# A change to a kernel

A Trainium2 kernel in raw Bass. Each change is traced through the code before it is run; then its result is given, and at the end why.

## The inputs

From the reference program:

~~~python
kernel_name = 'mk_seq_postln_d1_jaxref_r8_41ce86'
_drawn_inputs = setup_inputs
def setup_inputs(seed: int=0):
    np.random.seed(seed)
    _w = jnp.asarray
    def _L0_attn_setup():
        import jax, jax.numpy as jnp
        import numpy as np
        HEADS = 16
        DIM_HEAD = 64
        B, T, C = (4, 256, 128)
        def apply_rope(x):
            d = x.shape[-1]
            seq_len = x.shape[1]
            inv_freq = 1.0 / 10000.0 ** (jnp.arange(0, d, 2, dtype=jnp.float32) / d)
            pos = jnp.arange(seq_len, dtype=jnp.float32)
            ang = pos[:, None] * inv_freq[None, :]
            sin = jnp.sin(ang)[None]
            cos = jnp.cos(ang)[None]
            x1, x2 = (x[..., 0::2], x[..., 1::2])
            rot = jnp.stack([x1 * cos - x2 * sin, x1 * sin + x2 * cos], axis=-1)
            return rot.reshape(x.shape)
        key = jax.random.key(seed)
        ks = jax.random.split(key, 6)
        inner = HEADS * DIM_HEAD
        w = 0.02
        return {'x': jax.random.normal(ks[0], (B, T, C), dtype=jnp.float32), 'Wq': jax.random.normal(ks[1], (C, inner), dtype=jnp.float32) * w, 'Wk': jax.random.normal(ks[2], (C, inner), dtype=jnp.float32) * w, 'Wv': jax.random.normal(ks[3], (C, inner), dtype=jnp.float32) * w, 'Wo': jax.random.normal(ks[4], (inner, C), dtype=jnp.float32) * w, 'bo': jnp.zeros((C,), dtype=jnp.float32)}
    _L0_attn_in = _L0_attn_setup()
    def _L0_ffn_setup():
        import jax, jax.numpy as jnp
        import numpy as np
        B, S, H, E, K, I = (4, 256, 128, 8, 2, 512)
        GATE_EPS = 1e-06
        LN_EPS = 1e-05
        key = jax.random.key(seed)
        k0, k1, k2, k3 = jax.random.split(key, 4)
        x = jax.random.normal(k0, (B, S, H), jnp.float32)
        gate_w = jax.random.normal(k1, (E, H), jnp.float32) * np.float32(np.sqrt(2.0 / (H + E)))
        expert_bias = jnp.zeros((E,), jnp.float32)
        w_up = jax.random.normal(k2, (E, I, H), jnp.float32) * np.float32(np.sqrt(2.0 / (H + I)))
        w_down = jax.random.normal(k3, (E, H, I), jnp.float32) * np.float32(np.sqrt(2.0 / (H + I)))
        return {'x': x, 'gate_w': gate_w, 'expert_bias': expert_bias, 'w_up': w_up, 'w_down': w_down}
    _L0_ffn_in = _L0_ffn_setup()
    _d = {'L0_attn_x': _L0_attn_in['x'], 'L0_attn_Wq': _L0_attn_in['Wq'], 'L0_attn_Wk': _L0_attn_in['Wk'], 'L0_attn_Wv': _L0_attn_in['Wv'], 'L0_attn_Wo': _L0_attn_in['Wo'], 'L0_attn_bo': _L0_attn_in['bo'], 'L0_ffn_gate_w': _L0_ffn_in['gate_w'], 'L0_ffn_expert_bias': _L0_ffn_in['expert_bias'], 'L0_ffn_w_up': _L0_ffn_in['w_up'], 'L0_ffn_w_down': _L0_ffn_in['w_down']}
    _x0 = _d['L0_attn_x']
    _d['L0_attn_x'] = jax.random.normal(jax.random.fold_in(jax.random.key(seed), 1), (8, 512, 128), dtype=_x0.dtype)
    del _x0
    return _d
def setup_inputs(seed=0):
    import zlib
    import numpy as np
    out = dict(_drawn_inputs(seed))
    spreads = {'L0_attn_bo': (0.0, 0.1), 'L0_ffn_expert_bias': (0.0, 0.1)}
    factors = {'L0_attn_Wq': 8.0, 'L0_attn_Wk': 8.0}
    for name, (base, spread) in spreads.items():
        noise = np.random.default_rng([zlib.crc32(name.encode()), seed]).standard_normal(out[name].shape)
        drawn = base * np.exp(spread * noise) if base else spread * noise
        out[name] = jnp.asarray(drawn.astype(out[name].dtype))
    for name, factor in factors.items():
        out[name] = (out[name] * factor).astype(out[name].dtype)
    return out
~~~

## The kernel

This version passes the check below. Parts that the changes do not touch are left out, as marked.

~~~python
import concourse.bass as bass
from concourse import mybir
from contextlib import ExitStack
F32 = mybir.dt.float32
F32R = mybir.dt.float32r
ALU = mybir.AluOpType
ACT = mybir.ActivationFunctionType
AX = mybir.AxisListType
P = 128
B, T, C = 8, 512, 128
D = 64
HEADS = 16
PAIRS = HEADS // 2
E, I = 8, 512
QB = T // P
NT = B * QB
IB = I // P
UNITS = B * PAIRS
BLK = 2 * QB
ORDER = [(0, 3), (1, 3), (0, 2), (1, 2), (0, 0), (1, 0), (0, 1), (1, 1)]
GROUPS = [[3], [2, 0], [1]]
FIRST_OF = [0, 2, 6]
DONE_BY = [2, 6, 8]
VS = 4
VBLOCKS = B * PAIRS // VS * QB
K = 2
TILES = (B * T * K + E * (P - 1)) // P + 1
TILES += -TILES % 4
REGION = B * T + P
SPARE = E * REGION
Y0 = TILES * P
XT, GROUP = 16, 4
FRONT = B // 2
KNOWN = B - 2
EARLY = (KNOWN * T * K - E * (P - 1)) // P
EARLY -= EARLY % GROUP
AB_SEGMENTS, LATE_SEGMENTS = 2 * E, 4 * E
COMPLETE = [EARLY + E] * FRONT + [EARLY + 2 * E] * (KNOWN - FRONT) + [TILES - E, TILES]
BIG = 2.0 ** 20
ROW = C + 2
LN_EPS = 1e-5
# ... lines 42 to 65 stand in the diff
NEWTON = 3
NEG = -3.0e38
HUGE = 3.0e38
def build_block(nc, xT_h, x_h, wqk_h, wv_h, wo_h, bo_h, cos_h, sin_h, gate_h, ebias_h, wup_h, wdown_h, xrows, yrows, out_h):
    ctx = ExitStack()
    with ctx:
        def sb(name, shape, dtype=F32):
            return ctx.enter_context(nc.sbuf_tensor(name, shape, dtype))
        def ps(name, shape=(P, 512)):
            return ctx.enter_context(nc.psum_tensor(name, list(shape), F32))
        def sem(name):
            return ctx.enter_context(nc.semaphore(name))
# ... lines 78 to 81 left out
        bo_t = sb("bo_t", [P, C])
        gate_t = sb("gate_t", [P, E])
        ebias_t = sb("ebias_t", [P, E])
# ... lines 85 to 92 stand in the diff
        eps_t, eps_sum, eps_half = (sb(n, [P, 1]) for n in ("eps_t", "eps_sum", "eps_half"))
        warm = sb("warm", [P, 1])
        region = sb("region", [P, E])
        pad_rows = sb("pad_rows", [P, ROW])
        x_acc = sb("x_acc", [P, NT, C])
        x_next = sb("x_next", [P, T])
        x_hi, x_lo = ([sb(f"{n}{i}", [P, T], F32R) for i in range(2)] for n in ("x_hi", "x_lo"))
        wqk = sb("wqk", [P, PAIRS // 2, 2, 4 * P], F32R)
        wv_parts = sb("wv_parts", [P, 2, PAIRS * P], F32R)
        wo = [sb(f"wo{i}", [P, C]) for i in range(2)]
# ... lines 103 to 108 left out
        q_cos, q_rot, k_cos, k_rot = (shared[:, 2 * QB * VS * P + PAIRS * P + i * T:2 * QB * VS * P + PAIRS * P + i * T + T] for i in range(4))
# ... lines 110 to 119 left out
        mv = sb("mv", [P, QB, 2])
        rstd, var_eps, root_t = (sb(n, [P, QB]) for n in ("rstd", "var_eps", "root_t"))
# ... lines 122 to 134 left out
        pay = [sb(f"pay{i}", [P, QB, K, ROW]) for i in range(2)]
# ... lines 136 to 138 left out
        offset = sb("offset", [P, E])
        sums = [sb(f"sums{i}", [P, LATE_SEGMENTS + LATE_SEGMENTS + 1]) for i in range(2)]
        starts = sb("starts", [P, LATE_SEGMENTS + 1])
        starts_ab = sb("starts_ab", [P, AB_SEGMENTS + 1])
        first_row = sb("first_row", [P, LATE_SEGMENTS])
        base = sb("base", [P, LATE_SEGMENTS + 2])
        delta, past = (sb(n, [P, LATE_SEGMENTS + 1]) for n in ("delta", "past"))
        places = sb("places", [P, 2])
        table_e = sb("table_e", [2, TILES], I32)
        table_r = sb("table_r", [2, TILES], I32)
        tile_expert, tile_row = table_e[0:1, :], table_r[1:2, :]
        pad_at = sb("pad_at", [1, E], I32)
        wdown = sb("wdown", [P, E * IB, C])
        xt = [sb(f"xt{i}", [P, ROW])[:, :] for i in range(8)]
        xt += [t[:, i * ROW:i * ROW + ROW] for t, n in ((cos_t, 3), (sin_t, 3), (qT[1], 2)) for i in range(n)]
        xT = [sb(f"xT{i}", [P, P]) for i in range(4)]
        w_tile = [sb(f"w_tile{i}", [P, I]) for i in range(2)] + [qT[0], kT[0]]
# ... lines 156 to 163 stand in the diff
        sd2 = sb("sd2", [P, 2, NT])
        rstd2 = sb("rstd2", [P, 2, NT])
        shift2 = sb("shift2", [P, 2, NT])
        SB = [ps(f"SB{i}") for i in range(4)]
        TB = ps("TB", (P, 2, 512))
        AB = ps("AB")
# ... lines 170 to 176 stand in the diff
        wv_high, wv_split = sem("wv_high"), sem("wv_split")
        wqk_in = [sem(f"wqk_in{i}") for i in range(PAIRS // 2)]
# ... lines 179 to 181 left out
        pool_set = sem("pool_set")
# ... lines 183 to 190 left out
        y_read = sem("y_read")
# ... lines 192 to 200 left out
        refined, x1_ready = sem("refined"), sem("x1_ready")
        pay_copied, x1_kept = sem("pay_copied"), sem("x1_kept")
# ... lines 203 to 206 left out
        rows_sent = [sem(f"rows_sent{i}") for i in range(3)]
        pad_set, pads_ready, pads_sent = sem("pad_set"), sem("pads_ready"), sem("pads_sent")
        spare_sent = sem("spare_sent")
        tables_ready = sem("tables_ready")
        steps_set = sem("steps_set")
# ... lines 212 to 218 stand in the diff
        down_done, y_ready = sem("down_done"), sem("y_ready")
        y_turn = sem("y_turn")
        ys_sent = [sem(f"ys_sent{i}") for i in range(XT)]
        y_in = [sem(f"y_in{i}") for i in range(B)]
        y_summed = sem("y_summed")
        summed, spaced = sem("summed"), sem("spaced")
        counted = sem("counted")
        gathered1, gathered2 = sem("gathered1"), sem("gathered2")
# ... lines 227 to 233 stand in the diff
        def y_buf(b):
            flat = PT[b // 4][:, :, :, :].rearrange("p h b q -> p (h b q)")
            n = QB * K * C
            return flat[:, (b % 4) * n:(b % 4 + 1) * n].rearrange("p (t c) -> p t c", t=QB)
        block = ctx.enter_context(nc.Block())
        def wait(eng, semaphore, count):
            if not isinstance(count, int) or count > 0:
                eng.wait_ge(semaphore, count)
# ... lines 242 to 246 left out
        def tiles(eng, emit, late=None):
            for t in range(TILES):
                if t == EARLY and late is not None:
                    late()
                emit(t, t % XT, t == 0, t == TILES - 1)
        def values(engine, table, at, n, limit):
            return nc.values_load_multi_w_load_instructions(table[0:1, bass.ds(at, n)], engines=[engine], min_val=0, max_val=limit)[1]
# ... lines 254 to 260 stand in the diff
        def prefix(engine, done, n, dst):
# ... lines 262 to 268 left out
        def _(sp):
            def attention_loads(u, p, n, batch, first, last):
# ... lines 271 to 278 left out
                if n == 0 and not last_batch(batch):
                    wait(sp, x_high, batch)
                    wait(sp, x_split, batch)
                    if batch == 1:
                        sp.wait_ge(v_proj, 3 * QB)
                    sp.dma_start(x_next[:, :], xT_h[:, bass.ds(batch * T + T, T)]).then_inc(x_next_in, 16)
                wait(sp, y_done, u - 1)
                sp.dma_start(wo[p][:, :], wo_h[bass.ds((u % PAIRS) * P, P), :]).then_inc(wo_in[p], 16)
# ... lines 287 to 289 left out
                    load_x(batch + 1)
                if 1 <= u < 1 + E:
# ... lines 292 to 298 stand in the diff
                    if 0 in UP_AT[u]:
                        sp.wait_ge(pv_done, UNITS - VS)
                    if 4 in UP_AT[u]:
                        sp.wait_ge(wv_split, 2)
                    if 6 in UP_AT[u]:
                        sp.wait_ge(q_ready, UNITS)
# ... lines 305 to 310 left out
            def load_x(b):
                rows = x_h.rearrange("(t p) c -> p t c", p=P)
                sp.dma_start(x_acc[:, b * QB:b * QB + QB, :], rows[:, b * QB:b * QB + QB, :]).then_inc(x_in, 16)
            def load_up(e):
                sp.dma_start(wup[:, e * I:e * I + I], wup_h[:, e * I:e * I + I]).then_inc(w_in, 16)
            def copy_rows(b):
                sp.wait_ge(x1_ready, (QB + 1) * (b + 1))
                sp.dma_start(pay[b % 2][:, :, 1, 0:C], pay[b % 2][:, :, 0, 0:C]).then_inc(pay_copied, 16)
                sp.dma_start(x_acc[:, b * QB:b * QB + QB, :], pay[b % 2][:, :, 0, 0:C]).then_inc(x1_kept, 16)
            attention_units(attention_loads)
            for i in range(2):
                sp.wait_ge(rows_sent[i], 16 * QB * K * KNOWN // 2)
            sp.wait_ge(spare_sent, 16)
            sp.wait_ge(tables_ready, 1)
            def load_y(b):
                for s in range(XT):
                    sp.wait_ge(ys_sent[s], 16 * ((COMPLETE[b] - s + XT - 1) // XT))
                y_v = yrows[Y0:Y0 + B * T * K, :].rearrange("(t p k) c -> p t (k c)", p=P, k=K)
                sp.dma_start(y_buf(b), y_v[:, QB * b:QB * b + QB, :]).then_inc(y_in[b], 16)
            def send_pad(e):
                if e % GROUP == 0:
                    sp.wait_ge(pads_ready, 1)
                    pads[:] = values(mybir.EngineType.SP, pad_at, e, GROUP, SPARE)
                sp.dma_start(xrows[bass.ds(pads[e % GROUP], P), :], pad_rows[:, :]).then_inc(pads_sent, 16)
            pads = [None] * GROUP
            def last_rows():
                sp.wait_ge(rows_sent[2], 16 * QB * K * (B - KNOWN))
                sp.wait_ge(pads_sent, 16 * E)
                sp.wait_ge(tables_ready, 2)
            def tile_loads(t, s, first, last):
                if t == LAST_COPY:
                    copy_rows(B - 1)
                if t in LAST_PADS:
                    send_pad(LAST_PADS.index(t))
                if t == 8:
                    sp.wait_ge(scored, BLK * UNITS)
                    sp.wait_ge(k_read, UNITS)
                    sp.wait_ge(k_mul, UNITS)
# ... lines 349 to 364 stand in the diff
        def _(pool):
            nc.gpsimd.memset(ident[:, :], 0.0).then_inc(pool_set, 1)
# ... lines 367 to 381 stand in the diff
                                    base=0, pattern=[[-1, P]], channel_multiplier=1).then_inc(pool_set, 1)
            nc.gpsimd.affine_select(out=causal[:, T - P:T], in_=causal[:, T - P:T], compare_op=ALU.is_ge, fill=NEG,
                                    base=0, pattern=[[-1, P]], channel_multiplier=1).then_inc(pool_set, 1)
            pool.wait_ge(consts_in, 16 * 5)
            def rotate_q(u, p):
                pool.wait_ge(q_read, u + 1)
                nc.gpsimd.tensor_tensor(q_rot, q_rot, sin_t[:, :], ALU.mult).then_inc(q_mul, 1)
                wait(pool, scored, BLK * (u - 1))
                pool.wait_ge(q_mul, u + 1)
                nc.gpsimd.tensor_tensor(qT[p][:, :], q_cos, q_rot, ALU.add).then_inc(q_ready, 1)
            def rotate_k(u, p):
                pool.wait_ge(k_read, u + 1)
                nc.gpsimd.tensor_tensor(k_rot, k_rot, sin_t[:, :], ALU.mult).then_inc(k_mul, 1)
# ... lines 395 to 397 left out
            def split_weights(i):
# ... lines 399 to 401 left out
                nc.gpsimd.tensor_tensor(wqk[:, i, 1, :], w_stage[i][:, :], wqk[:, i, 0, :], ALU.subtract).then_inc(w_split, 1)
            def split_values(i):
# ... lines 404 to 407 left out
                nc.gpsimd.tensor_tensor(wv_parts[:, 1, half], wv[:, half], wv_parts[:, 0, half], ALU.subtract).then_inc(wv_split, 1)
            def norm_tile(b, i):
                if i == 0:
                    pool.wait_ge(refined, NEWTON * 3 * (b + 1))
                    wait(pool, rows_sent[b % 2], 16 * QB * K * (b // 2))
# ... lines 413 to 419 stand in the diff
                name_rows(b)
            def rows_ready(b):
                pool.wait_ge(routed, ROUTE * b + SLOTS)
                pool.wait_ge(pay_copied, 16 * (b + 1))
            def send_row(b, choice):
                i, k = choice // K, choice % K
                nc.gpsimd.indirect_dma_start(
                    out=xrows, out_offset=bass.IndirectOffsetOnAxis(ap=slot[b % 2][:, k, i:i + 1], axis=0),
                    in_=pay[b % 2][:, i, k, :], in_offset=None).then_inc(sent(b), 16)
            def split_x(batch, u):
                pool.wait_ge(x_high, batch + 1)
                nc.gpsimd.tensor_tensor(x_lo[(batch + 1) % 2][:, :], x_next[:, :], x_hi[(batch + 1) % 2][:, :],
                                        ALU.subtract).then_inc(x_split, 1)
# ... lines 433 to 443 left out
            def done(ins):
                steps[0] += 1
                ins.then_inc(counted, 1)
                pool.wait_ge(counted, steps[0])
# ... lines 448 to 452 left out
            def count_front():
                pool.wait_ge(routed, ROUTE * FRONT)
                done(nc.gpsimd.memset(sums[0][:, 0:ZERO + 1], 0.0))
                done(nc.gpsimd.memset(sums[1][:, 0:ZERO + 1], 0.0))
                done(nc.gpsimd.memset(base[:, 0:1], 0.0))
                done(nc.gpsimd.memset(base[:, LATE_SEGMENTS + 1:LATE_SEGMENTS + 2], BIG))
                whole(begun, 1.0)
            def count_full():
                pool.wait_ge(routed, ROUTE * KNOWN)
                whole(full, -1.0)
                done(nc.gpsimd.tensor_tensor(held[:, :], begun[:, :], full[:, :], ALU.subtract))
# ... lines 464 to 475 left out
            def attention(u, p, n, batch, first, last):
# ... lines 477 to 499 left out
                if 2 <= u < 2 + PAIRS // 2:
                    pool.wait_ge(q_ready, u + 3)
# ... lines 502 to 513 stand in the diff
            rows_ready(B - 2)
            u = UNITS - 1
            for choice, (step, count) in enumerate((
                    (maxed, BLK * u), (maxed, BLK * UNITS), (exped, BLK * UNITS), (pt_ready, 3 * u + 3), (pv_done, UNITS),
# ... lines 518 to 552 stand in the diff
                nc.gpsimd.tensor_tensor(f_acc[:, QB * b:QB * b + QB, :], y[:, :, 0:C], y[:, :, C:K * C],
                                        ALU.add).then_inc(y_summed, 1)
# ... lines 555 to 566 stand in the diff
        def _(pe):
            def project(bank, n, which, batch):
                at = (n % 2) * 2 * P + which * P
# ... lines 570 to 787 left out
            def route_last(t):
                b = B - 1
                if t == LAST_TURN:
                    transpose_x1(b, None)
                if t == LAST_LOGITS:
                    logits(b, None)
                if t == LAST_RANK:
                    pe.wait_ge(routed, ROUTE * b + LOGITS_READ)
                    rank(b, None)
                if t == LAST_TABLE + 6:
                    turn_places(1, route_bank(b))
            def ffn(t, s, first, last):
# ... lines 800 to 806 stand in the diff
# ... lines 807 to 816 left out
        def _(act):
# ... lines 818 to 894 left out
            def ffn(t, s, first, last):
# ... lines 896 to 903 left out
                if t == LAST_PICK + 1:
# ... lines 905 to 937 stand in the diff
            def done(ins):
                steps[0] += 1
                ins.then_inc(chain, 1)
                dve.wait_ge(chain, steps[0])
            swap = [i ^ 1 for i in range(32)]
            def rope_q(u):
                dve.wait_ge(q_proj, u + 1)
                wait(dve, q_ready, u)
# ... lines 946 to 961 left out
            def mask_max(u, j):
                h, qb = ORDER[j]
                group = [qb in members for members in GROUPS].index(True)
                n, at = (qb + 1) * P, 3 * P * GROUPS[group].index(qb)
# ... lines 966 to 970 left out
            def scale_y(u, p):
# ... lines 972 to 978 left out
                for h in range(2):
                    if h == 1:
                        dve.wait_ge(y_read, 2 * u + 1)
                    for i in range(QB):
                        tile = x_tile(u // PAIRS, i)
                        last = nc.vector.scalar_tensor_tensor(
# ... lines 985 to 1117 left out
            def find_places(of, limit, n, col):
                done(nc.vector.tensor_tensor(delta[:, 0:n], base[:, 1:n + 1], base[:, 0:n], ALU.subtract))
                done(nc.vector.tensor_scalar(past[:, 0:n], of[:, 0:n], col[:, :], None, ALU.is_le))
                nc.vector.tensor_tensor_reduce(out=delta[:, 0:n], in0=past[:, 0:n], in1=delta[:, 0:n], scale=1.0, scalar=0.0,
                                               op0=ALU.mult, op1=ALU.add, accum_out=places[:, 1:2])
                done(nc.vector.tensor_tensor_reduce(out=past[:, 0:n], in0=past[:, 0:n], in1=expert_step[:, 0:n], scale=1.0,
                                                    scalar=0.0, op0=ALU.mult, op1=ALU.add, accum_out=places[:, 0:1]))
                nc.vector.tensor_scalar(places[:, 1:2], places[:, 1:2], row_col[:, :], float(limit), ALU.add,
                                        ALU.min).then_inc(places_ready, 1)
# ... lines 1127 to 1156 left out
            def final_table(step):
# ... lines 1158 to 1165 left out
                    done(nc.vector.tensor_scalar(lengths(3), lengths(3), 0.0, None, ALU.max))
                if step == 2:
                    prefix(nc.vector, done, LATE_SEGMENTS, starts)
                if step == 3:
                    done(nc.vector.scalar_tensor_tensor(out=base[:, 1:LATE_SEGMENTS + 1], in0=starts[:, 0:LATE_SEGMENTS],
                                                        scalar=float(-P), in1=first_row[:, :], op0=ALU.mult, op1=ALU.add))
                if step == 4:
                    find_places(starts, SPARE, LATE_SEGMENTS + 1, late_col)
                if step == 8:
                    write_tables(1, route_bank(B - 1), slice(EARLY, TILES))
            def attention(u, p, n, batch, first, last):
                if first:
# ... lines 1178 to 1183 left out
                    dve.wait_ge(pool_set, POOL_SET)
# ... lines 1185 to 1225 left out
            def take_expert(t, e):
                wait(dve, up_done, t - AHEAD + 1)
                nc.vector.tensor_copy(w_tile[t % AHEAD][:, :], wup[:, bass.ds(e * I, I)]).then_inc(w_ready, 1)
            next_experts = []
            def route_last(t):
                b = B - 1
                if t == 0:
                    scale_y(UNITS - 1, 1)
                    normalize(b)
                if t in LAST_BEFORE:
                    count_late(LAST_BEFORE.index(t))
                if t == LAST_SEED:
                    seed_root(b)
                    refine_root(b, 0)
# ... lines 1240 to 1245 stand in the diff
                    read_logits(b)
                    shift_logits(b)
                if t == LAST_PICK + 1:
                    mark_first(b)
# ... lines 1250 to 1256 stand in the diff
                if t == LAST_PLACE:
# ... lines 1258 to 1273 stand in the diff
                    dve.wait_ge(w_in, 16 * 2 * E)
# ... lines 1275 to 1278 left out
                if t + AHEAD < TILES:
                    if t % GROUP == 0:
                        next_experts[:] = experts(t + AHEAD, GROUP)
# ... lines 1282 to 1289 stand in the diff
                dve.wait_ge(gathered1, b + 1)
# ... lines 1291 to 1302 stand in the diff
                last.then_inc(added, 1)
            def stats_half(b):
                dve.wait_ge(added, b + 1)
                for i in range(QB * b, QB * b + QB):
                    last = nc.vector.bn_stats(st2[:, 1, i, :], f_acc[:, i, :])
                last.then_inc(gathered2, 1)
                dve.wait_ge(gathered2, b + 1)
# ... lines 1310 to 1337 stand in the diff
    ang = (np.arange(T, dtype=np.float32)[None, :] * inv_freq[:, None]).astype(np.float32)
# ... lines 1339 to 1342 left out
def kernel(**inputs):
# ... lines 1344 to 1350 left out
    arrays = {
# ... lines 1352 to 1362 left out
        "wdown": a["ffn_w_down"].reshape(E, C, IB, P).transpose(3, 0, 2, 1).reshape(P, E * IB, C),
    }
    arrays = {f"in_{k}": np.ascontiguousarray(v) for k, v in arrays.items()}
    nc = bacc.Bacc("TRN2", target_bir_lowering=False, num_devices=1)
    args = [nc.dram_tensor(k, v.shape, mybir.dt.from_np(v.dtype), kind="ExternalInput").ap() for k, v in arrays.items()]
    args.append(nc.dram_tensor("xrows", (SPARE + P, ROW), F32, kind="Internal").ap())
    args.append(nc.dram_tensor("yrows", (Y0 + B * T * K, C), F32, kind="Internal").ap())
    out = nc.dram_tensor("out_0", (B * T, C), F32, kind="ExternalOutput").ap()
    build_block(nc, *args, out)
    r = run_bass_kernel_spmd(nc, [arrays], core_ids=[0])
    return r.results[0]["out_0"].reshape(B, T, C)
~~~

## The check

Each version is built for the chip and then run in the instruction-level simulator with its race detector on. The run must end, and the outputs must be finite and agree with the reference within bounds. A version can fail by a data race, a semaphore race, a deadlock, NaN or inf, wrong values, a read of memory that it has not written, or a refusal by the build. The simulator fills memory that was never written with NaN and refuses most reads of bytes that still belong to an earlier tile. The race detector takes semaphore waits and drains, with what follows from them, as order. Queue order serves between TensorE's matmuls and transposes, except in the row-tile case below; on another engine it does not order a compute instruction's write after an earlier compute instruction's read, whatever the distance. It also counts as data races, when nothing orders them, two engines on one PSUM bank and 32-partition quadrant, reads included; two matmuls from different row tiles of one tiling mode into one bank and quadrant; and two Pool instructions in which different Q7 cores both read or both write the same 16 partitions, the cores being counted from each operand's start partition. A wait on an engine's compute instruction covers its earlier compute instructions. Most reads of SBUF or PSUM bytes last written under another tensor's name are refused, padding included.

## Change 1, to the kernel above

~~~diff
--- before.py
+++ after.py
@@ -42,24 +42,25 @@
 SEED, LOGITS_READ, SHIFTED, CHOSEN, RANKS_READ, SLOTS, ROUTE = 5, 6, 8, 19, 24, 32, 32
 HIGH_AT, SPLIT_AT = 1, 3
 STATS_AT, NORM_AT, TURN_AT, LOGITS_AT, PICK_AT, CHOOSE_AT, PLACE_AT = 1, 2, 3, 4, 5, 6, 7
-FRONT_AT, FULL_AT, SUMS_AT, EARLY_AT = (FRONT + 1) * PAIRS, UNITS - 6, UNITS - 5, UNITS - 2
+FRONT_AT, FULL_AT, SUMS_AT, EARLY_AT = (FRONT + 1) * PAIRS, UNITS - 4, UNITS - 3, UNITS - 2
 BIAS_AT = 3
 UP_AT = {58: (4,), 59: (5,), 60: (0, 1), 61: (2, 3), 62: (6, 7)}
-POOL_SET = 12
+POOL_SET = 11
 MAGIC = 1.5 * 2.0 ** 23
 STEPS_AT, STEPS_SET = 12, 4 + 2 * 4 + 1
 COUNTED_FRONT, COUNTED = 8, 8 + 9 + 4 + 5
 I32 = mybir.dt.int32
 BF16 = mybir.dt.bfloat16
-LAST_SEED, LAST_NORM, LAST_TURN, LAST_LOGITS, LAST_PICK, LAST_CHOOSE, LAST_RANK, LAST_PLACE, LAST_TABLE = 1, 2, 6, 7, 8, 11, 13, 15, 17
-LAST_COPY, LAST_BEFORE = 24, (3, 5, 6, 10)
-LAST_SENDS = (15, 16, 17, 18, 19, 20, 21, 22)
-LAST_PADS = (32, 33, 34, 35, 36, 37, 38, 39)
-META = 10
-SUM_AT = {0: 56, 1: 58, 2: 60, 3: 62, 4: 66, 5: 68}
-STATS2_AT = {0: 57, 1: 59, 2: 61, 3: 63, 4: 67, 5: 69}
-INSIDE = len(STATS2_AT)
-LATE_STATS_AT, SUM_ROOT_AT = {2: 6, 5: 7}, {3: 6, 6: 7}
+LAST_SEED, LAST_NORM, LAST_TURN, LAST_LOGITS, LAST_PICK, LAST_CHOOSE, LAST_RANK, LAST_PLACE, LAST_TABLE = 1, 3, 5, 6, 7, 10, 11, 14, 15
+LAST_COPY, LAST_BEFORE = 20, (5, 6, 9, 11)
+LAST_SENDS = (14, 15, 16, 17, 18, 19, 20, 21)
+LAST_PADS = (25, 26, 27, 28, 29, 30, 31, 32)
+LOAD_AT = {0: 63, 1: 64, 2: 65, 3: 66, 4: 71, 5: 71}
+SUM_AT = {0: 56, 1: 58, 2: 60, 3: 62}
+STATS2_AT = {0: 57, 1: 59, 2: 61, 3: 63}
+ROOT_AT, ROOT_REST_AT = 64, 65
+ADD_AT = {0: 66, 1: 67, 2: 68, 3: 68}
+HALF_AT = {0: 69, 1: 70, 2: 71, 3: 71}
 AHEAD = GROUP
 GATE_EPS = 1e-6
 ROOT_SEED = float(0x5F3759DF)
@@ -85,8 +86,7 @@
         order = sb("order", [P, E])
         before_t = sb("before_t", [P, P], BF16)
         ones_t = sb("ones_t", [P, P], BF16)
-        row_id = sb("row_id", [P, NT, K])
-        pad_id = sb("pad_id", [P, TILES])
+        row_id = sb("row_id", [P, NT, K], I32)
         tile_col, late_col, row_col = (sb(n, [P, 1]) for n in ("tile_col", "late_col", "row_col"))
         region_late = sb("region_late", [P, E])
         expert_step = sb("expert_step", [P, LATE_SEGMENTS + 1])
@@ -156,8 +156,8 @@
         hT = [sb(f"hT{i}", [P, I]) for i in range(2)] + [x_next]
         w_stage = [w_tile[0], w_tile[1], hT[0], hT[1]]
         ys = [sb(f"ys{i}", [P, C])[:, :] for i in range(4)] + [t[:, i * C:i * C + C] for t in (OT[0], OT[1], kT[1]) for i in range(4)]
-        y_row = sb("y_row", [P, XT], I32)
-        y_weight = sb("y_weight", [P, XT])
+        row_bits = sb("row_bits", [P, FRONT * QB], I32)
+        root_f = sb("root_f", [P, FRONT * QB])
         f_acc = Pr_all[:, :, :].rearrange("p b (n c) -> p (b n) c", c=C)
         st2 = sb("st2", [P, 2, NT, 6])
         mv2 = sb("mv2", [P, 2, NT, 2])
@@ -170,7 +170,7 @@
         OB = ps("OB")
         def v_bank(block):
             return [SB[3][:, :], TB[:, 0, :], TB[:, 1, :], OB[:, :]][block]
-        XB, HB, FB = [AB[:, 0:P], TB[:, 1, 0:P]], [SB[0], SB[1], SB[3]], [OB[:, 0:C], TB[:, 0, 0:C]]
+        XB, HB, FB = [AB[:, 0:P], TB[:, 1, 0:P]], SB[0:3], [OB[:, 0:C], TB[:, 0, 0:C]]
         consts_in = sem("consts_in")
         x_in = sem("x_in")
         x0_in, wv_in, x_next_in = sem("x0_in"), sem("wv_in"), sem("x_next_in")
@@ -212,7 +212,6 @@
         places_ready, places_turned = sem("places_ready"), sem("places_turned")
         w_in = sem("w_in")
         xt_in = [sem(f"xt_in{i}") for i in range(XT)]
-        meta_taken, row_taken = sem("meta_taken"), sem("row_taken")
         x_tr, xT_ready = sem("x_tr"), sem("xT_ready")
         up_done, gelu_done = sem("up_done"), sem("gelu_done")
         w_ready = sem("w_ready")
@@ -227,7 +226,7 @@
         var1, var2, root1, root2 = (sem(n) for n in ("var1", "var2", "root1", "root2"))
         inverted1, inverted2 = sem("inverted1"), sem("inverted2")
         added, factors_ready, normed2 = sem("added"), sem("factors_ready"), sem("normed2")
-        last_normed = sem("last_normed")
+        last_normed, end_normed = sem("last_normed"), sem("end_normed")
         out_sent = sem("out_sent")
         def x_tile(b, i):
             return x_acc[:, bass.ds(b * QB + i, 1), :].rearrange("p a c -> p (a c)")
@@ -254,7 +253,7 @@
         def sent(b):
             return rows_sent[2] if b >= KNOWN else rows_sent[b % 2]
         def route_bank(b):
-            return SB[2] if b == B - 1 else AB
+            return SB[3] if b == B - 1 else AB
         ZERO = LATE_SEGMENTS
         def lengths(i):
             return sums[0][:, ZERO + 1 + E * i:ZERO + 1 + E * i + E]
@@ -292,7 +291,7 @@
                     e = u - 1
                     sp.dma_start(wdown[:, e * IB:e * IB + IB, :], wdown_h[:, e * IB:e * IB + IB, :]).then_inc(w_in, 16)
                 if u == 1:
-                    sp.wait_ge(pad_set, 1)
+                    sp.wait_ge(pad_set, 2)
                     sp.dma_start(xrows[SPARE:SPARE + P, :], pad_rows[:, :]).then_inc(spare_sent, 16)
                 if u in UP_AT:
                     sp.wait_ge(maxed, BLK * u + DONE_BY[0])
@@ -349,16 +348,21 @@
                 if t % GROUP == 0:
                     rows[:] = values(mybir.EngineType.SP, tile_row, t, GROUP, SPARE)
                 wait(sp, x_tr, t - XT + 1)
-                wait(sp, meta_taken, t - XT + 1)
+                wait(sp, ys_sent[s], 16 * (t // XT))
                 sp.dma_start(xt[s], xrows[bass.ds(rows[t % GROUP], P), :]).then_inc(xt_in[s], 16)
+                for b, at in LOAD_AT.items():
+                    if t == at:
+                        load_y(b)
             rows = [None] * GROUP
             tiles(sp, tile_loads, last_rows)
-            for b in range(B):
+            for b in range(KNOWN, B):
                 load_y(b)
             out_v = out_h.rearrange("(t p) c -> p t c", p=P)
             for b in range(B):
                 sp.wait_ge(normed2, b + 1)
                 sp.wait_ge(last_normed, b + 1)
+                if b == B - 1:
+                    sp.wait_ge(end_normed, 1)
                 sp.dma_start(out_v[:, QB * b:QB * b + QB, :], f_acc[:, QB * b:QB * b + QB, :]).then_inc(out_sent, 16)
             sp.wait_ge(out_sent, 16 * B)
         @block.gpsimd
@@ -367,15 +371,16 @@
             nc.gpsimd.memset(causal[:, :], 0.0).then_inc(pool_set, 1)
             nc.gpsimd.iota(order[:, :], pattern=[[-1, E]], base=E, channel_multiplier=0,
                            allow_small_or_imprecise_dtypes=True).then_inc(pool_set, 1)
-            nc.gpsimd.memset(pad_rows[:, :], 0.0).then_inc(pad_set, 1)
+            nc.gpsimd.memset(pad_rows[:, 0:C + 1], 0.0).then_inc(pad_set, 1)
+            nc.gpsimd.iota(pad_rows[:, C + 1:C + 2].bitcast(I32), pattern=[[0, 1]], base=0, channel_multiplier=1).then_inc(pad_set, 1)
             nc.gpsimd.memset(before_t[:, :], 1.0).then_inc(pool_set, 1)
             nc.gpsimd.memset(ones_t[:, :], 1.0).then_inc(pool_set, 1)
             for dst, pattern, first, step in (
-                    (row_id[:, :, :], [[K * P, NT], [1, K]], Y0, K), (pad_id[:, :], [[P, TILES]], 0, 1),
+                    (row_id[:, :, :], [[K * P, NT], [1, K]], Y0, K),
                     (next_row, [[REGION, E]], 0, 0), (region[:, :], [[REGION, E]], 0, 0)):
                 nc.gpsimd.iota(dst, pattern=pattern, base=first, channel_multiplier=step,
                                allow_small_or_imprecise_dtypes=True).then_inc(pool_set, 1)
-            pool.wait_ge(pool_set, 9)
+            pool.wait_ge(pool_set, 8)
             nc.gpsimd.affine_select(out=before_t[:, :], in_=before_t[:, :], compare_op=ALU.is_gt, fill=0.0,
                                     base=0, pattern=[[1, P]], channel_multiplier=-1).then_inc(pool_set, 1)
             nc.gpsimd.affine_select(out=ident[:, :], in_=ident[:, :], compare_op=ALU.not_equal, fill=1.0,
@@ -413,7 +418,7 @@
                 nc.gpsimd.tensor_scalar(pay[b % 2][:, i, 0, 0:C], x_acc[:, b * QB + i, :], mv[:, i, 0:1], rstd[:, i:i + 1],
                                         ALU.subtract, ALU.mult).then_inc(x1_ready, 1)
             def name_rows(b):
-                nc.gpsimd.tensor_copy(pay[b % 2][:, :, :, C + 1], row_id[:, b * QB:b * QB + QB, :]).then_inc(x1_ready, 1)
+                nc.gpsimd.tensor_copy(pay[b % 2][:, :, :, C + 1].bitcast(I32), row_id[:, b * QB:b * QB + QB, :]).then_inc(x1_ready, 1)
             def norm_x1(b):
                 for i in range(QB):
                     norm_tile(b, i)
@@ -502,12 +507,6 @@
                     split_weights(u - 2)
                 if 2 + PAIRS // 2 <= u < 4 + PAIRS // 2:
                     split_values(u - 2 - PAIRS // 2)
-            def take_meta(t):
-                s = t % XT
-                wait(pool, ys_sent[s], 16 * (t // XT))
-                pool.wait_ge(xt_in[s], 16 * (t // XT + 1))
-                nc.gpsimd.tensor_scalar(y_row[:, s:s + 1], xt[s][:, C + 1:C + 2], pad_id[:, t:t + 1], None, ALU.max).then_inc(row_taken, 1)
-                nc.gpsimd.tensor_copy(y_weight[:, s:s + 1], xt[s][:, C:C + 1]).then_inc(meta_taken, 1)
             rotate_q(0, 0)
             rotate_q(1, 1)
             attention_units(attention)
@@ -518,35 +517,23 @@
                     (y_done, UNITS), (y_read, 2 * UNITS), (xT_ready, 2))):
                 pool.wait_ge(step, count)
                 send_row(B - 2, choice)
-                if choice == QB * K - 2:
-                    take_meta(0)
-                    take_meta(1)
-            for t in range(2, META):
-                take_meta(t)
             def send_y(t, s, first, last):
                 pool.wait_ge(y_ready, t + 1)
-                pool.wait_ge(row_taken, t + 1)
                 pool.sem_inc(y_turn, 1)
                 nc.gpsimd.indirect_dma_start(
-                    out=yrows, out_offset=bass.IndirectOffsetOnAxis(ap=y_row[:, s:s + 1], axis=0),
+                    out=yrows, out_offset=bass.IndirectOffsetOnAxis(ap=xt[s][:, C + 1:C + 2].bitcast(I32), axis=0),
                     in_=ys[s], in_offset=None).then_inc(ys_sent[s], 16)
-                if t + META < TILES:
-                    take_meta(t + META)
-                route_last(t)
-            def route_last(t):
-                b = B - 1
-                if t in (LAST_NORM, LAST_NORM + 1):
-                    i = 2 * (t - LAST_NORM)
-                    norm_tile(b, i)
-                    norm_tile(b, i + 1)
-                if t == LAST_NORM + 1:
-                    name_rows(b)
+                space()
                 if t in LAST_SENDS:
                     if t == LAST_SENDS[0]:
-                        rows_ready(b)
-                    send_row(b, LAST_SENDS.index(t))
-                    nc.gpsimd.memset(k_rot[:, 0:2 * C], 0.0).then_inc(spaced, 1)
-                    pool.wait_ge(spaced, LAST_SENDS.index(t) + 1)
+                        rows_ready(B - 1)
+                    send_row(B - 1, LAST_SENDS.index(t))
+                    space()
+            spaces = [0]
+            def space():
+                wait(pool, spaced, spaces[0])
+                nc.gpsimd.memset(k_rot[:, 0:2 * C], 0.0).then_inc(spaced, 1)
+                spaces[0] += 1
             def sum_choices(b):
                 y = y_buf(b)
                 pool.wait_ge(y_in[b], 16)
@@ -555,12 +542,12 @@
             tiles(pool, send_y)
             def norm_last(b):
                 i = QB * b + QB - 1
-                pool.wait_ge(factors_ready, b + 1)
+                pool.wait_ge(factors_ready, max(b - FRONT + 2, 1))
                 nc.gpsimd.tensor_scalar(f_acc[:, i, :], f_acc[:, i, :], mv2[:, 1, i, 0:1], rstd2[:, 1, i:i + 1],
                                         ALU.subtract, ALU.mult).then_inc(last_normed, 1)
-            sum_choices(B - 2)
+            sum_choices(KNOWN)
             for b in range(B):
-                if b == 2:
+                if b == FRONT:
                     sum_choices(B - 1)
                 norm_last(b)
         @block.tensor
@@ -800,7 +787,7 @@
                 e = None if first else expert(t - 1)
                 if t + 1 < TILES:
                     if t + 1 == 2:
-                        pe.wait_ge(y_read, 2 * UNITS)
+                        pe.wait_ge(y_read, 2 * UNITS - 1)
                     up(t + 1)
                 if t + 3 < TILES:
                     transpose_x(t + 3)
@@ -905,33 +892,39 @@
                     exp_logits(B - 1)
                     nc.scalar.activation(warm[:, :], eps_t[:, :], ACT.Gelu)
             def weight_y(t):
-                act.wait_ge(meta_taken, t + 1)
                 act.wait_ge(down_done, t + 1)
-                nc.scalar.activation(ys[t % XT], FB[t % 2], ACT.Copy, scale=y_weight[:, t % XT:t % XT + 1]).then_inc(y_ready, 1)
+                nc.scalar.activation(ys[t % XT], FB[t % 2], ACT.Copy, scale=xt[t % XT][:, C:C + 1]).then_inc(y_ready, 1)
             tiles(act, ffn)
             weight_y(TILES - 1)
             def root_sum(first, end):
                 of = slice(QB * first, QB * end)
                 act.wait_ge(var1, end)
                 nc.scalar.activation(sd2[:, 0, of], mv2[:, 0, of, 1], ACT.Sqrt, bias=eps_sum[:, 0:1], scale=4.0).then_inc(root1, 1)
-            def root_half(b):
-                of = slice(QB * b, QB * b + QB)
-                act.wait_ge(var2, b + 1)
+            def root_half(first, end):
+                of = slice(QB * first, QB * end)
+                act.wait_ge(var2, end)
                 nc.scalar.activation(sd2[:, 1, of], mv2[:, 1, of, 1], ACT.Sqrt, bias=eps_half[:, 0:1]).then_inc(root2, 1)
-            def norm2_of(b):
-                act.wait_ge(factors_ready, b + 1)
-                for i in range(QB * b, QB * b + QB - 1):
+            def norm2_of(b, n):
+                act.wait_ge(factors_ready, max(b - FRONT + 2, 1))
+                for i in range(QB * b, QB * b + n):
                     last = nc.scalar.activation(f_acc[:, i, :], f_acc[:, i, :], ACT.Identity,
                                                 bias=shift2[:, 1, i:i + 1], scale=rstd2[:, 1, i:i + 1])
                 last.then_inc(normed2, 1)
-            root_sum(0, INSIDE)
-            for k in range(B + 1):
-                if k in SUM_ROOT_AT:
-                    root_sum(SUM_ROOT_AT[k], SUM_ROOT_AT[k] + 1)
-                if k >= 1:
-                    norm2_of(k - 1)
-                if k < B:
-                    root_half(k)
+            root_half(0, FRONT)
+            norm2_of(0, QB - 1)
+            root_sum(FRONT, KNOWN)
+            for b in range(1, FRONT):
+                norm2_of(b, QB - 1)
+            for b in range(FRONT, KNOWN):
+                root_half(b, b + 1)
+            root_sum(KNOWN, KNOWN + 1)
+            for b in range(FRONT, KNOWN):
+                norm2_of(b, QB - 1)
+            root_sum(B - 1, B)
+            root_half(KNOWN, KNOWN + 1)
+            norm2_of(KNOWN, QB - 1)
+            root_half(B - 1, B)
+            norm2_of(B - 1, QB - 2)
         @block.vector
         def _(dve):
             steps = [0]
@@ -1240,6 +1233,8 @@
                 if t == LAST_SEED + 1:
                     refine_root(b, 1)
                     refine_root(b, 2)
+                if t == LAST_NORM:
+                    norm_rows(b)
                 if t == LAST_TURN + 1:
                     copy_x1T(b)
                 if t == LAST_PICK:
@@ -1250,7 +1245,7 @@
                 if t == LAST_CHOOSE:
                     drop_first(b)
                     mark_second(b)
-                if t == LAST_CHOOSE + 2:
+                if t == LAST_CHOOSE + 1:
                     choose(b)
                 if t == LAST_PLACE - 1:
                     read_ranks(b)
@@ -1258,16 +1253,45 @@
                     place_rows(b)
                 if LAST_TABLE <= t < LAST_TABLE + 9:
                     final_table(t - LAST_TABLE)
-                for b, at in SUM_AT.items():
-                    if t == at:
-                        dve.wait_ge(y_in[b], 16)
-                        y = y_buf(b)
-                        nc.vector.tensor_tensor(f_acc[:, QB * b:QB * b + QB, :], y[:, :, 0:C], y[:, :, C:K * C],
-                                                ALU.add).then_inc(summed, 1)
-                for b, at in STATS2_AT.items():
-                    if t == at:
-                        dve.wait_ge(summed, b + 1)
+                for b in range(FRONT):
+                    if t == SUM_AT[b]:
+                        sum_two(b)
+                    if t == STATS2_AT[b]:
                         stats_sum(b)
+                if t == ROOT_AT:
+                    seed_front()
+                if t == ROOT_REST_AT:
+                    refine_front(2)
+                for b in range(FRONT):
+                    if t == ADD_AT[b]:
+                        add_x1(b)
+                    if t == HALF_AT[b]:
+                        stats_half(b)
+            def norm_rows(b):
+                dve.wait_ge(refined, NEWTON * 3 * (b + 1))
+                dve.wait_ge(rows_sent[b % 2], 16 * QB * K * (b // 2))
+                for i in range(QB):
+                    nc.vector.tensor_scalar(pay[b % 2][:, i, 0, 0:C], x_acc[:, b * QB + i, :], mv[:, i, 0:1], rstd[:, i:i + 1],
+                                            ALU.subtract, ALU.mult).then_inc(x1_ready, 1)
+                nc.vector.tensor_copy(pay[b % 2][:, :, :, C + 1].bitcast(I32), row_id[:, b * QB:b * QB + QB, :]).then_inc(x1_ready, 1)
+            def sum_two(b):
+                dve.wait_ge(y_in[b], 16)
+                y = y_buf(b)
+                nc.vector.tensor_tensor(f_acc[:, QB * b:QB * b + QB, :], y[:, :, 0:C], y[:, :, C:K * C], ALU.add).then_inc(summed, 1)
+            front = slice(0, FRONT * QB)
+            def seed_front():
+                dve.wait_ge(var1, FRONT)
+                done(nc.vector.tensor_scalar(sd2[:, 0, front], mv2[:, 0, front, 1], 4.0, 4 * LN_EPS, ALU.mult, ALU.add))
+                done(nc.vector.tensor_scalar(row_bits[:, :], sd2[:, 0, front].bitcast(I32), 1, None, ALU.arith_shift_right))
+                done(nc.vector.tensor_scalar(rstd2[:, 0, front].bitcast(I32), row_bits[:, :], -1.0, ROOT_SEED, ALU.mult, ALU.add))
+                refine_front(1)
+            def refine_front(n):
+                for i in range(n):
+                    root = rstd2[:, 0, front]
+                    done(nc.vector.tensor_tensor(root_f[:, :], root, root, ALU.mult))
+                    done(nc.vector.scalar_tensor_tensor(out=root_f[:, :], in0=root_f[:, :], scalar=-0.5, in1=sd2[:, 0, front],
+                                                        op0=ALU.mult, op1=ALU.mult))
+                    done(nc.vector.scalar_tensor_tensor(out=root, in0=root_f[:, :], scalar=1.5, in1=root, op0=ALU.add, op1=ALU.mult))
             def ffn(t, s, first, last):
                 if first:
                     dve.wait_ge(tables_ready, 1)
@@ -1282,8 +1306,10 @@
                     take_expert(t + AHEAD, next_experts[t % GROUP])
                 route_last(t)
             def stats_sum(b):
-                if b >= INSIDE:
-                    dve.wait_ge(y_summed, b - INSIDE + 1)
+                if b >= KNOWN:
+                    dve.wait_ge(y_summed, b - KNOWN + 1)
+                else:
+                    dve.wait_ge(summed, b + 1)
                 for i in range(QB * b, QB * b + QB):
                     last = nc.vector.bn_stats(st2[:, 0, i, :], f_acc[:, i, :])
                 last.then_inc(gathered1, 1)
@@ -1291,12 +1317,9 @@
                 for i in range(QB * b, QB * b + QB):
                     last = nc.vector.bn_aggr(mv2[:, 0, i, :], st2[:, 0, i, :])
                 last.then_inc(var1, 1)
-            tiles(dve, ffn)
-            def invert_sum(n, first, end):
-                of = slice(QB * first, QB * end)
-                dve.wait_ge(root1, n)
-                nc.vector.reciprocal(rstd2[:, 0, of], sd2[:, 0, of]).then_inc(inverted1, 1)
             def add_x1(b):
+                if b == 0:
+                    dve.wait_ge(x1_kept, 16 * B)
                 for i in range(QB * b, QB * b + QB):
                     last = nc.vector.scalar_tensor_tensor(out=f_acc[:, i, :], in0=f_acc[:, i, :], scalar=rstd2[:, 0, i:i + 1],
                                                           in1=x_acc[:, i, :], op0=ALU.mult, op1=ALU.add)
@@ -1310,28 +1333,44 @@
                 for i in range(QB * b, QB * b + QB):
                     last = nc.vector.bn_aggr(mv2[:, 1, i, :], st2[:, 1, i, :])
                 last.then_inc(var2, 1)
-            def factors(b):
-                of = slice(QB * b, QB * b + QB)
-                dve.wait_ge(root2, b + 1)
+            tiles(dve, ffn)
+            def invert_sum(n, first, end):
+                of = slice(QB * first, QB * end)
+                dve.wait_ge(root1, n)
+                nc.vector.reciprocal(rstd2[:, 0, of], sd2[:, 0, of]).then_inc(inverted1, 1)
+                dve.wait_ge(inverted1, n)
+            def factors(n, first, end):
+                of = slice(QB * first, QB * end)
+                dve.wait_ge(root2, n)
                 nc.vector.reciprocal(rstd2[:, 1, of], sd2[:, 1, of]).then_inc(inverted2, 1)
-                dve.wait_ge(inverted2, b + 1)
+                dve.wait_ge(inverted2, n)
                 nc.vector.scalar_tensor_tensor(out=shift2[:, 1, of], in0=mv2[:, 1, of, 0], scalar=-1.0,
                                                in1=rstd2[:, 1, of], op0=ALU.mult, op1=ALU.mult).then_inc(factors_ready, 1)
-            dve.wait_ge(x1_kept, 16 * B)
-            invert_sum(1, 0, INSIDE)
-            dve.wait_ge(inverted1, 1)
-            for k in range(B + 1):
-                if k in LATE_STATS_AT:
-                    stats_sum(LATE_STATS_AT[k])
-                if INSIDE <= k < B:
-                    invert_sum(k - INSIDE + 2, k, k + 1)
-                    dve.wait_ge(inverted1, k - INSIDE + 2)
-                if k < B:
-                    add_x1(k)
-                if k >= 1:
-                    factors(k - 1)
-                if k < B:
-                    stats_half(k)
+            for b in range(FRONT, KNOWN):
+                sum_two(b)
+                stats_sum(b)
+                if b == FRONT:
+                    factors(1, 0, FRONT)
+            invert_sum(1, FRONT, KNOWN)
+            for b in range(FRONT, KNOWN):
+                add_x1(b)
+                stats_half(b)
+            stats_sum(KNOWN)
+            factors(2, FRONT, FRONT + 1)
+            factors(3, FRONT + 1, KNOWN)
+            invert_sum(2, KNOWN, KNOWN + 1)
+            add_x1(KNOWN)
+            stats_sum(B - 1)
+            stats_half(KNOWN)
+            invert_sum(3, B - 1, B)
+            add_x1(B - 1)
+            factors(4, KNOWN, KNOWN + 1)
+            stats_half(B - 1)
+            factors(5, B - 1, B)
+            i = NT - 2
+            dve.wait_ge(factors_ready, 5)
+            nc.vector.tensor_scalar(f_acc[:, i, :], f_acc[:, i, :], mv2[:, 1, i, 0:1], rstd2[:, 1, i:i + 1], ALU.subtract,
+                                    ALU.mult).then_inc(end_normed, 1)
 def rope_tables():
     import numpy as np
     inv_freq = (np.float32(1.0) / np.float32(10000.0) ** (np.arange(0, D, 2, dtype=np.float32) / np.float32(D))).astype(np.float32)
~~~

### Trace

1. Hunks in order.
- Constants: later FULL_AT/SUMS_AT, `POOL_SET = 11`, mostly earlier LAST_* steps, new LOAD_AT, ROOT_AT, ADD_AT, HALF_AT.
- `row_id` becomes I32 and `pad_id` goes. `y_row`/`y_weight` go; `row_bits`/`root_f` arrive.
- `HB` becomes SB0..2, and the last batch's `route_bank` becomes SB3.
- `meta_taken`/`row_taken` go; `end_normed` arrives.
- SP: `pad_set` count 2, `ys_sent` wait before xt loads, `load_y(0..5)` inside the tile loop.
- Pool: integer row ids, pad ids by iota, `take_meta` removed, offsets read from `xt[s]`, `space()` after each send, last-batch norm moved away.
- PE: `y_read` wait reduced by one.
- ACT: scale read from `xt`, new tail order.
- DVE: `norm_rows`, `seed_front`, in-loop adds and stats, new tail.

2. Constants. TILES = (8192+1016)//128+1 = 72. EARLY = 5128//128 = 40. COMPLETE = 48 four times, 56 twice, 64, 72. `pool_set` has five sets plus three iotas = 8, matching `pool.wait_ge(pool_set, 8)`. The old pair was 9 and 12, so three selects follow and 11 is right. `pad_set` gets two increments, matching 2.

3. Do the xt, ys and offset bytes still have order? For t=16, s=0, SP waits `ys_sent[0]` >= 16, so tile 0's scatter has finished reading ys[0] and the offset column. That send followed `y_ready`, so the ACT scale read is also over. ACT writes ys[0] for t=16 after `down_done` 17, which follows the load of xt tile 16 and therefore that same `ys_sent` wait. The Pool offset read for t follows `y_ready` t+1, ACT, PE and `xt_in`. The removed meta waits are replaced by this chain.

4. Integer payloads. `pay[..., C + 1].bitcast(I32)` is written from I32 `row_id` by Pool, and by DVE for batch 7. Values are below 2^24, where the fp32 datapath is exact. The DMAs copy bits, and `copy_rows` moves only 0:C. `pad_rows` column C+1 holds p.

5. Pad destinations. Formerly `max` with `pad_id[t]` gave each tile its own rows t*128+p. Now every pad row j names yrows row j. Within one tile pads are a run starting at j=0, or all 128 rows of the spare block, so each DMA names each row once. Across tiles, partial tiles and spare tiles all write rows 0..127. The real routing gives 64 full tiles' worth plus about half a tile per expert, so a few spare tiles are likely and neighbouring sends hit the same rows. Does anything order send t after send t-1? `pool.wait_ge(y_ready, t + 1)` and `space()` do not wait for `ys_sent`; only the slot wait sixteen tiles later does. The Trainium skill's DMA page says two DMAs on one queue are not ordered in their writes. Values are harmless, since no `load_y` reads rows below Y0. As physical accesses these are unordered writes. Whether the detector resolves scattered rows, or orders one Pool queue, is not shown. The earlier code overlapped `load_y` with later scatters, so whole-tensor treatment is excluded. This stays open.

6. `x1_ready` now has two incrementers. DVE's increments for batch 7 follow DVE's routing of batch 6, which needed Pool's 35, so counts 36..40 come only after Pool's. `norm_rows` waits `refined` 72 and `rows_sent[1]` 384 = 16·8·3, the sends of batches 1, 3, 5. The `x1_kept` DMA of batch 5 also reads pay[1]. The printed Pool path had no explicit wait on it either, and the deciding lines may be among those left out; DVE does wait `w_in` 256 at the start. Open but weak.

7. PSUM banks. up(2) now writes SB2 after `y_read` 127, where it wrote SB3 after 128. This fits head 0's y in SB2 and head 1's in SB3; the defining lines are left out. The last batch's routing uses SB3 from PE t=5, after DVE's `norm_rows`, which follows `scale_y(UNITS - 1, 1)` in the chain. HB no longer names SB3, so up and routing stay apart.

8. Could the earlier schedule deadlock? At SP t=25, `pads_ready` may be missing. Tiles 0..24 are loaded, so PE runs ffn(21) with `turn_places`, and up(23) in ffn(22); DVE t=23 needs `up_done` 24 and is met. Pool t=14 waits `pay_copied` 128, issued at SP t=20, which needs only early tiles. PE rank t=11 against DVE choose t=11 keeps the old 13/13 relation. Nothing cyclic appears.

9. In-loop y. `load_y(0)` at SP t=63 waits for tiles 0..47, and that step's slot needs tile 47. DVE at t=56 waits `y_in[0]`, which does not depend on DVE's later steps. The pairs 58/64, 60/65 and 62/66 need tiles 48, 49, 50. `load_y(4)` and `load_y(5)` at 71 need 56 tiles, and slot 71 needs tile 55. No cycle. y_buf uses separate slices.

10. `space()` writes k_rot from t=0. The list before it waits `maxed` BLK*UNITS, so the last k rotation's reads are over. The loads of experts 6 and 7 wait on `q_ready`, which suggests wup ends at q_rot; the alias lines are left out. Successive memsets are ordered by `wait(pool, spaced, spaces[0])`.

11. `seed_front`: x = 4var+4eps, the shift and seed in integer form, then three Newton steps root·(1.5-0.5·x·root²). Each is closed by `done`. Algebra agrees with 1/sqrt, and `add_x1(0)` at 66 comes after 65.

12. Tail counts. `factors` 1..5 cover batches 0-3, 4, 5, 6, 7, and max(b-2, 1) gives 1,1,1,1,2,3,4,5. `root2` takes 1..5 with `var2` 4..8; `root1` 1..3 with `var1` 6, 7, 8. ACT `root_sum(4,6)` precedes DVE `invert_sum(1)`. `root_sum(6,7)` needs `stats_sum(6)`, which needs `y_summed` 1. Pool's second sum follows `norm_last(0..3)`, needing only factor 1. `factors(4)` needs `root_half(6,7)`, with `var2` 7 given before it. All resolve.

13. Output. Batch 7 tiles 28 and 29 go to ACT, 30 to DVE, 31 to Pool, and SP waits `normed2`, `last_normed` and `end_normed`. No tile is missed.

14. Weighing. Semaphore counts, values and slot reuse hold. The riskiest new access is the shared pad rows of yrows, which no wait orders between neighbouring scatters; the result is never read, so values survive, and only a detector resolving scattered rows would stop it. Second is `norm_rows` over pay[1]. The forecast is a pass, with a data race as the alternative.

Verdict before the run: it passes the check (chance of passing: 64 in 100).

### Result

The version failed with a data race.

~~~text
RaceCondition: Single-core race (core 0)
WRITE(yrows) without proper synchronization with prior op WRITE(yrows) that updates ys_sent12 to 64, but this WRITE only waited on ys_sent12 >= 48. Both are SDMA packets (numbered per (queue, engine) ring, over the whole run, in the order their producers registered them): prior is packet #124 on SWDGE queue 0 (qPoolDynamic) engine 7; current is packet #125 on SWDGE queue 0 (qPoolDynamic) engine 0: different SDMA engines of one queue, and nothing but a waited semaphore orders packets across engines. Remedy: wait the earlier DMA's semaphore before issuing the later one, or keep every packet of o [cut]
Prior Instruction I-3162 :  PL DMACopy out=[dt.float32@yrows_set:[[128, 17408], [1, 128]]] in=[dt.float32@kT1_set:[[512, 128], [1, 128]], dt.int32@sin_t_set+259:[[512, 128], [1, 1]], R[Pool_last_index_3160]] queue=qPoolDynamic mode=Copy oob_is_err=True cce_op=AluOpType.bypass single_packet=False ant_dge_precooked=False  update:S[ys_sent12]+=16
Current Instruction I-3169 :  PL DMACopy out=[dt.float32@yrows_set:[[128, 17408], [1, 128]]] in=[dt.float32@kT1_set+128:[[512, 128], [1, 128]], dt.int32@sin_t_set+389:[[512, 128], [1, 1]], R[Pool_last_index_3167]] queue=qPoolDynamic mode=Copy oob_is_err=True cce_op=AluOpType.bypass single_packet=False ant_dge_precooked=False  update:S[ys_sent13]+=16
~~~

## Trying a fix

Step 5 found this. `ys_sent12` at 64 is tile 60 and 48 is its slot wait; `ys_sent13` is tile 61, on engine 0 against engine 7. Both name yrows rows from `pad_rows`, so `send_y` must wait for the preceding scatter, which covers partial and spare tiles alike.

~~~diff
--- before.py
+++ after.py
@@ -520,4 +520,5 @@
             def send_y(t, s, first, last):
                 pool.wait_ge(y_ready, t + 1)
+                wait(pool, ys_sent[(t - 1) % XT], 16 * ((t - 1) // XT + 1))
                 pool.sem_inc(y_turn, 1)
                 nc.gpsimd.indirect_dma_start(
~~~

Before tile 61 the wait is `ys_sent[12]` >= 64, the full count of tile 60; each send now follows all earlier ones by the chain. At t=0 the count is 0 and the helper emits nothing. The awaited DMA is always issued earlier by Pool, so no cycle arises. No tile or memory is added. The remaining risk is a fault in the tail, after tile 61, that the first one hid. Chance of passing: 80 in 100.

The patched version passed the check.

The pass confirms that tile scatters with no wait between them were the whole fault the check met; the patched version was not run on a chip. The wait cures it but adds more order than needed: full tiles, whose rows are unique, now wait too, so the overlap of neighbouring scatters is given up. Giving each tile its own pad rows again, as `pad_id` did, would mend it elsewhere.

## Why change 1 failed

Two DMAs that may write the same bytes are not ordered by sharing a queue. The message says so for packets across engines, and the DMA page agrees. Before the change `pad_id[:, t:t + 1], None, ALU.max` gave the pads of each tile rows of their own, and real rows have unique ids from `Y0`. On a chip the overlap would hurt nothing: `load_y` starts at `Y0`, so those bytes are never read.

The trace in hindsight. The forecast was wrong. Step 5 found the pair, neighbouring scatters onto shared pad rows, and noted that `space()` does not wait for `ys_sent`. It then left the matter open over "Whether the detector resolves scattered rows, or orders one Pool queue", and step 14 turned that doubt into a pass.

Both halves could be answered before the run. The kernel before the change already issued tile scatters with no `ys_sent` wait between neighbours and passed, with pads kept apart only by `pad_id`, so the checker evidently worked below the level of the whole tensor. Queue order was already denied by the DMA page that the step itself cited, and the check accepts semaphore waits and drains as order. Step 14's "the result is never read, so values survive" is true but answers wrong values, not a data race.

The second suspicion, step 6's `norm_rows` writing pay[1] without a printed `x1_kept` wait, stands unchanged in the patched version, which passed. The slot and count arithmetic of steps 9 and 12 recounts correctly.

To carry over. When a change alters the destination rows of DMAs, padding included, check whether two DMAs in flight together can write the same DRAM row, even one never read; two writes by DMAs on one Pool queue are not ordered without a semaphore wait or an explicit drain.
